# A change to a kernel

A Trainium2 kernel in raw Bass. Each change is traced through the code before it is run; then its result is given, and at the end why.

## The inputs

From the reference program:

~~~python
kernel_name = 'mk_decoder_postln_d1_seqx_r8_c48b53'
~~~

The reference program's inputs, by name, type and shape:

~~~text
x: float32 [64, 64, 256]
ctx_2048: float32 [64, 64, 256]
itok_BxS_0_1023: int32 [64, 64]
L0_attn_Wq: float32 [256, 2048]
L0_attn_Wk: float32 [256, 2048]
L0_attn_Wv: float32 [256, 2048]
L0_attn_Wproj: float32 [2048, 256]
L0_attn_q_rms_w: float32 [128]
L0_attn_k_rms_w: float32 [128]
L0_attn_subln_w: float32 [128]
L0_xattn_W_kvc: float32 [256, 64]
L0_xattn_W_dq: float32 [256, 96]
L0_xattn_W_uq: float32 [96, 2048]
L0_xattn_W_qr: float32 [96, 1024]
L0_xattn_W_uk: float32 [64, 2048]
L0_xattn_W_kr: float32 [64, 64]
L0_xattn_W_uv: float32 [64, 2048]
L0_xattn_W_o: float32 [2048, 256]
L0_ffn_w_gate: float32 [1024, 256]
L0_ffn_w_up: float32 [1024, 256]
L0_ffn_w_down: float32 [256, 1024]
~~~

## The kernel

This version passes the check below. Parts that the changes do not touch are left out, as marked.

~~~python
import concourse.bass as bass
from concourse import mybir
from concourse.alu_op_type import AluOpType as ALU
from contextlib import ExitStack
F32 = mybir.dt.float32
BF16 = mybir.dt.bfloat16
I32 = mybir.dt.int32
ACT = mybir.ActivationFunctionType
AX = mybir.AxisListType.X
P = 128
B, T, C = 64, 64, 256
TOK = B * T
H, D = 16, 128
CC = C // P
TILE = 512
NT = TOK // TILE
PB = TILE // P
HT = TILE // 2
NB = TOK // P
# ... lines 20 to 26 left out
NEG = -1e30
EXP_LN = "natural_log_exp_and_others"
LOOKBACK = 8
WCOLS = 3 * CC * D + C
MAGIC = 12582912.0
PASSES = ((0, 0), (0, 1), (1, 0))
def wait(eng, sem, count):
    if not isinstance(count, int) or count > 0:
        eng.wait_ge(sem, count)
# ... lines 36 to 39 left out
def slots(eng, slot, heads, inner=NT, lags=4, peel_last=False):
    last = heads * inner
    for j in range(inner):
        slot(0, j, j, lambda lag: lag <= j)
    looped = heads - 1 if peel_last else heads
    if looped > 1:
        with eng.Fori(1, looped) as h:
            for j in range(inner):
                slot(h, j, h * inner + j, lambda lag: True)
    for n in range(looped * inner, last):
        slot(heads - 1, n - looped * inner, n, lambda lag: True)
    for j in range(lags - 1):
        slot(heads, j, last + j, lambda lag: lag > j)
def at(tile, i):
    return tile[:, i] if isinstance(i, int) else tile[:, bass.ds(i, 1)].squeeze(1)
def build(nc, a, out):
    ctx = ExitStack()
    with ctx:
        def sem(name):
            return ctx.enter_context(nc.semaphore(name))
        def sb(name, shape, dt, where=ctx):
            return where.enter_context(nc.sbuf_tensor(name, shape, dt))
        X = sb("X", [P, NB, C], F32)
# ... lines 63 to 65 left out
        norm1, norm2 = (Norm(nc, X, eps_col, sem, sb, tag) for tag in ("ln1", "ln2"))
        with ExitStack() as part:
            self_attention(nc, a, X, norm1, ident, eps_col, late, sem, lambda n, s, d: sb(n, s, d, part), part)
        with ExitStack() as part:
            cross_attention(nc, a, X, norm1, norm2, ident, late, sem, lambda n, s, d: sb(n, s, d, part), part)
        with ExitStack() as part:
            feed_forward(nc, a, X, norm2, eps_col, ident, late, out, sem, lambda n, s, d: sb(n, s, d, part), part)
def self_attention(nc, a, X, norm, ident, eps_col, late, sem, sb, part):
# ... lines 74 to 77 left out
    bias = sb("bias", [P, H, T], F32)
# ... lines 79 to 92 left out
    def ps(name, n=TILE):
        return part.enter_context(nc.psum_tensor(name, [P, n], F32))
    qkssP, kP, svP, qyssP = ps("qkssP"), ps("kP"), ps("svP"), ps("qyssP")
    pyP, projP = ps("pyP", 2 * TILE), ps("projP", PB * C)
# ... lines 97 to 100 left out
    s_q, s_k, s_v, s_s, s_pt, s_y, s_proj = (sem("a_" + n) for n in ("q", "k", "v", "s", "pt", "y", "proj"))
# ... lines 102 to 107 left out
    s_bias, s_top, s_exp, s_eps, s_acc = (sem("a_" + n) for n in ("bias", "top", "exp", "eps", "acc"))
# ... lines 109 to 118 left out
    with nc.Block() as block:
        @block.sync
        def _(sp):
            xsrc = a["xT"].rearrange("(c p) t -> p c t", p=P)
            def load_x(i):
                sp.dma_start(x_stage[:, i % 2], xsrc[:, :, i * TILE:(i + 1) * TILE]).then_inc(s_xld[i % 2], 16)
            def load_w(h):
                sp.dma_start(w_stage[:, :], a["wqkvp"][h * P:(h + 1) * P, :] if isinstance(h, int)
# ... lines 127 to 129 left out
            for k, n in enumerate(("q_rms_w", "k_rms_w", "subln_w")):
                sp.dma_start(qkw[:, k:k + 1], a["L0_attn_" + n].rearrange("(p o) -> p o", o=1)).then_inc(s_const, 16)
            sp.dma_start(ident[:, :], a["ident"]).then_inc(s_const, 16)
            load_x(1)
            sp.dma_start(bias[:, :, :], a["bias"].rearrange("p (h n) -> p h n", h=H)).then_inc(s_biasld, 16)
            sp.wait_ge(s_wlo, 2)
            load_w(1)
            sp.wait_ge(s_xlo, 1)
            load_x(2)
            sp.dma_start(X[:, :, :], a["x"].rearrange("(n p) c -> p n c", p=P)).then_inc(s_xtok, 16)
            for i in range(3, NT):
                sp.wait_ge(s_xlo, i - 1)
                load_x(i)
            for dst, src, signal in late["loads"]:
                sp.dma_start(dst, src).then_inc(signal, 16)
            csrc = a["ctxT"].rearrange("(c p) t -> p c t", p=P)
            for i in range(2):
                sp.wait_ge(s_xlo, NT - 1 + i)
                sp.dma_start(x_stage[:, i % 2], csrc[:, :, i * TILE:(i + 1) * TILE]).then_inc(late["s_ctx"][i % 2], 16)
            with sp.Fori(2, H) as h:
                sp.wait_ge(s_wlo, 2 * h)
                load_w(h)
        @block.tensor
        def _(pe):
# ... lines 154 to 160 left out
            def row_square_sums(col, sq, low):
                last = None
                for b in range(PB):
                    for i, part_ in enumerate((high(sq, slice(None), b * P, (b + 1) * P), low[:, b * P:(b + 1) * P])):
                        last = nc.tensor.matmul(qyssP[:, col + b:col + b + 1], part_, ones[:, 0:1], start=(i == 0), stop=(i == 1))
                return last
            def slot(g, j, n, has):
                t, parity = j % NT, j // NT % 2
                tok = slice(t * TILE, (t + 1) * TILE)
# ... lines 170 to 197 left out
                if has(3):
                    wait(pe, s_yl, n - 2)
                    wait(pe, s_acc, n - 3)
                    for b in range(PB):
                        for i, (u, z) in enumerate(PASSES):
                            y_part = high(y, slice(None), b * P, (b + 1) * P) if u == 0 else yl[:, b * P:(b + 1) * P]
                            last = nc.tensor.matmul(projP[:, b * C:(b + 1) * C], y_part, W[:, (j - 3) // NT % 2, z, 3 * CC * D:],
                                                    start=(i == 0), stop=(i == 2))
                    last.then_inc(s_proj, 1)
                if has(0):
# ... lines 208 to 212 left out
                    for z in range(2):
                        for p in range(2):
                            cols = slice(p * HT, (p + 1) * HT)
                            last = nc.tensor.matmul(qkssP[p * T:(p + 1) * T, 0:HT], ones[:, :], k_sql[:, cols] if z else high(k_sq, slice(None), cols.start, cols.stop),
                                                    start=(z == 0), stop=(z == 1))
                    last.then_inc(s_kss, 1)
                if has(1):
# ... lines 220 to 225 left out
                    for i in range(PB):
                        for k, (u, z) in enumerate(PASSES):
                            for p in range(2):
                                own = slice(p * HT + i * T, p * HT + (i + 1) * T)
                                last = nc.tensor.matmul(svP[p * T:(p + 1) * T, i * T:(i + 1) * T], q_parts[u][:, own], k_parts[z][:, own],
                                                        start=(k == 0), stop=(k == 2))
                    last.then_inc(s_s, 1)
                if has(2):
# ... lines 234 to 237 left out
                    for m in range(PB // 2):
                        for p in range(2):
                            d = slice((2 * p + m) * D, (2 * p + m + 1) * D)
                            col = slice(m * P + p * T, m * P + (p + 1) * T)
                            for k, (u, z) in enumerate(PASSES):
                                for half in range(2):
                                    rows = slice(half * T, (half + 1) * T)
# ... lines 245 to 247 left out
                    last.then_inc(s_y, 1)
            pe.wait_ge(s_init, 1)
            pe.wait_ge(s_const, 4 * 16)
            slots(pe, slot, H // HL, STEPS, peel_last=True)
        @block.scalar
        def _(act):
# ... lines 254 to 256 left out
            def high_w(h, parity, part_):
                cols = slice(part_ * WP, (part_ + 1) * WP)
# ... lines 259 to 261 left out
            def slot(g, j, n, has):
                if has(3):
                    wait(act, s_y, n - 2)
# ... lines 265 to 276 left out
                if has(2):
                    wait(act, s_top, n - 1)
                    wait(act, s_pt, n - 2)
                    wait(act, s_eps, n - 2)
                    for b in range(PB):
                        last = nc.scalar.activation(probs[:, b, :], scores[:, b, :], ACT.Exp, bias=ntop[:, b:b + 1], accum_out=total[:, b:b + 1])
# ... lines 283 to 289 left out
                if has(1) or has(3):
                    cols = slice(0 if has(1) else PB, 2 * PB if has(3) else PB)
# ... lines 292 to 296 left out
                    nc.scalar.activation(r[:, cols], r[:, cols], ACT.Exp, scale=-0.5).then_inc(s_r, 1)
                if has(2):
                    wait(act, s_pt, n - 1)
                    wait(act, s_y, n - 2)
                    nc.scalar.activation(pth[:, :], pyP[:, 0:HT], ACT.Copy).then_inc(s_pte, 1)
                if has(0):
                    wait(act, s_s, n - 1)
                    nc.scalar.activation(kh[:, j % 2, :], kP[:, :], ACT.Copy, scale=qkw[:, 3:4]).then_inc(s_ke, 1)
                    wait(act, s_kss, n + 1)
                    wait(act, s_srk, n - 1)
                    nc.scalar.activation(rk[:, j % 2, :], qkssP[:, 0:HT], ACT.Ln, bias=eps_col[:, :], scale=1.0 / D).then_inc(s_kln, 1)
                    wait(act, s_kln, n + 1)
                    nc.scalar.activation(rk[:, j % 2, :], rk[:, j % 2, :], ACT.Exp, scale=-0.5).then_inc(s_rk, 1)
# ... lines 310 to 319 left out
            slots(act, slot, H // HL, STEPS, peel_last=True)
        @block.vector
        def _(dve):
            def low_x(i):
                dve.wait_ge(s_xhi, i + 1)
                nc.vector.tensor_tensor(xT[:, 1, :, i * TILE:(i + 1) * TILE], x_stage[:, i % 2], xT[:, 0, :, i * TILE:(i + 1) * TILE],
                                        ALU.subtract).then_inc(s_xlo, 1)
            def scale_w(h):
                wait(dve, s_wld, 16 * (h + 1))
                wp = w_stage[:, 3 * CC * D:]
                nc.vector.tensor_scalar(wp, wp, qkw[:, 2:3], None, ALU.mult).then_inc(s_wsc, 1)
            def mask_of(i):
                m = late["mask"][:, i * BT:(i + 1) * BT, :]
                dve.wait_ge(late["s_square"], 2 * i + 2)
                nc.vector.tensor_scalar(m, m, (LOOKBACK / 2) ** 2, NEG, ALU.is_gt, ALU.mult)
            def slot(g, j, n, has):
                if has(2):
                    row = at(bias, HL * g + (j - 2) // NT)
# ... lines 338 to 341 left out
                    nc.vector.tensor_tensor(svP[:, 0:HT], svP[:, 0:HT], rk[:, j % 2, :], ALU.mult).then_inc(s_srk, 1)
# ... lines 343 to 345 left out
                    for b in range(PB):
                        last = nc.vector.scalar_tensor_tensor(scores[:, b, :], svP[:, b * T:(b + 1) * T], r[:, b:b + 1], row, ALU.mult, ALU.add)
# ... lines 348 to 350 left out
                if has(4):
# ... lines 352 to 357 left out
                    for b in range(PB):
                        acc = X[:, jj * PB + b, :]
                        last = nc.vector.scalar_tensor_tensor(acc, projP[:, b * C:(b + 1) * C], r[:, PB + b:PB + b + 1], acc, ALU.mult, ALU.add)
# ... lines 361 to 365 left out
                if has(2):
                    wait(dve, s_exp, n - 1)
                    wait(dve, s_mean, n - 1)
                    nc.vector.scalar_tensor_tensor(eps_qy[:, j % 2, PB:2 * PB], total[:, :], EPS, total[:, :], ALU.mult, ALU.mult).then_inc(s_eps, 1)
                if has(0):
                    wait(dve, s_v, n + 1)
                    wait(dve, s_y, n - 3)
                    nc.vector.tensor_copy(v[:, j % 4, :], svP[:, :]).then_inc(s_ve, 1)
                if has(1) or has(3):
                    cols = slice(0 if has(1) else PB, 2 * PB if has(3) else PB)
                    if has(1):
                        wait(dve, s_qss, n)
                    if has(3):
                        wait(dve, s_yss, n - 2)
                        wait(dve, s_eps, n - 2)
                    wait(dve, s_rln, n - 1)
                    nc.vector.scalar_tensor_tensor(mean_sq[:, cols], qyssP[:, cols], 1.0 / D, eps_qy[:, (j - 3) % 2, cols],
                                                   ALU.mult, ALU.add).then_inc(s_mean, 1)
# ... lines 384 to 386 left out
                if has(2):
                    wait(dve, s_pte, n - 1)
                    wait(dve, s_y, n - 2)
                    nc.vector.tensor_tensor(ptl[:, :], pyP[:, 0:HT], pth[:, :], ALU.subtract).then_inc(s_ptl, 1)
                if has(0):
# ... lines 392 to 394 left out
                    nc.vector.scalar_tensor_tensor(kl[:, s, :], kP[:, :], qkw[:, 3:4], kh[:, s, :], ALU.mult, ALU.subtract).then_inc(s_kl, 1)
# ... lines 396 to 409 left out
            nc.vector.scalar_tensor_tensor(qkw[:, 3:4], qkw[:, 0:1], D ** -0.5, qkw[:, 1:2],
                                           ALU.mult, ALU.mult).then_inc(s_qkw, 1)
            scale_w(0)
            dve.wait_ge(s_qkw, 1)
            slots(dve, slot, H // HL, STEPS, lags=5, peel_last=True)
        @block.gpsimd
        def _(pool):
            def low_part(dst, src):
                return nc.gpsimd.tensor_tensor(dst[:, :], src[:, :], high(src, slice(None), 0, TILE), ALU.subtract)
            def low_w(h, parity, part_):
                cols = slice(part_ * WP, (part_ + 1) * WP)
                wait(pool, s_whi, 2 * h + part_ + 1)
                nc.gpsimd.tensor_tensor(W[:, parity, 1, cols], w_stage[:, cols], W[:, parity, 0, cols], ALU.subtract).then_inc(s_wlo, 1)
            def square_of_tile(i):
# ... lines 424 to 426 left out
                nc.gpsimd.tensor_tensor(m, segf[:, i * BT:(i + 1) * BT].unsqueeze(2).to_broadcast([P, BT, T]),
                                        keys[:, :].unsqueeze(1).to_broadcast([P, BT, T]), ALU.subtract).then_inc(s_square, 1)
                pool.wait_ge(s_square, 2 * i + 1)
                nc.gpsimd.tensor_tensor(m, m, m, ALU.mult).then_inc(s_square, 1)
            def slot(g, j, n, has):
# ... lines 432 to 438 left out
                if has(0):
# ... lines 440 to 447 left out
                    nc.gpsimd.tensor_tensor(ql[:, j % 2, :], q[:, j % 2, :], high_of(q, j % 2), ALU.subtract).then_inc(s_ql, 1)
                    wait(pool, s_ve, n + 1)
                    wait(pool, s_y, n - 3)
                    nc.gpsimd.tensor_tensor(vl[:, j % 4, :], v[:, j % 4, :], high_of(v, j % 4), ALU.subtract).then_inc(s_vl, 1)
# ... lines 452 to 458 left out
            slots(pool, slot, H // HL, STEPS, peel_last=True)
class Norm:
    def __init__(self, nc, X, eps_col, sem, sb, tag):
        self.nc, self.X, self.eps_col = nc, X, eps_col
        self.stats = sb(tag + "_stats", [P, NB, 6], F32)
        self.mean, self.var = sb(tag + "_mean", [P, NB], F32), sb(tag + "_var", [P, NB], F32)
        self.gap, self.rstd, self.shift = (sb(f"{tag}_{n}", [P, NB], F32) for n in ("gap", "rstd", "shift"))
        self.s_stats, self.s_small, self.s_ln, self.s_rstd, self.s_shift = (sem(f"{tag}_{n}") for n in ("stats", "small", "ln", "rstd", "shift"))
    def statistics(self, block):
        return self.nc.vector.bn_stats(at(self.stats, block), at(self.X, block)).then_inc(self.s_stats, 1)
    def moments(self, dve):
        nc, stats, mean, gap, var = self.nc, self.stats, self.mean, self.gap, self.var
        dve.wait_ge(self.s_stats, NB)
        nc.vector.tensor_tensor(mean[:, :], stats[:, :, 1], stats[:, :, 4], ALU.add).then_inc(self.s_small, 1)
        nc.vector.tensor_tensor(gap[:, :], stats[:, :, 1], stats[:, :, 4], ALU.subtract).then_inc(self.s_small, 1)
        nc.vector.tensor_tensor(var[:, :], stats[:, :, 2], stats[:, :, 5], ALU.add).then_inc(self.s_small, 1)
        dve.wait_ge(self.s_small, 3)
        nc.vector.tensor_scalar(mean[:, :], mean[:, :], 0.5, None, ALU.mult).then_inc(self.s_small, 1)
        nc.vector.scalar_tensor_tensor(gap[:, :], gap[:, :], 0.25, gap[:, :], ALU.mult, ALU.mult).then_inc(self.s_small, 1)
        dve.wait_ge(self.s_small, 5)
        nc.vector.scalar_tensor_tensor(var[:, :], var[:, :], 1.0 / C, gap[:, :], ALU.mult, ALU.add).then_inc(self.s_small, 1)
    def roots(self, act):
        act.wait_ge(self.s_small, 6)
        self.nc.scalar.activation(self.rstd[:, :], self.var[:, :], ACT.Ln, bias=self.eps_col[:, :]).then_inc(self.s_ln, 1)
        act.wait_ge(self.s_ln, 1)
        self.nc.scalar.activation(self.rstd[:, :], self.rstd[:, :], ACT.Exp, scale=-0.5).then_inc(self.s_rstd, 1)
    def shifts(self, dve):
        dve.wait_ge(self.s_rstd, 1)
        self.nc.vector.scalar_tensor_tensor(self.shift[:, :], self.mean[:, :], -1.0, self.rstd[:, :], ALU.mult, ALU.mult).then_inc(self.s_shift, 1)
    def by_vector(self, block):
        x = self.X[:, block, :]
        return self.nc.vector.tensor_scalar(x, x, self.mean[:, block:block + 1], self.rstd[:, block:block + 1], ALU.subtract, ALU.mult)
    def by_scalar(self, block):
        x = self.X[:, block, :]
        return self.nc.scalar.activation(x, x, ACT.Identity, bias=self.shift[:, block:block + 1], scale=self.rstd[:, block:block + 1])
def cross_weights(a, sem, sb):
    x_stage = sb("x_stage", [P, 2, CC, TILE], F32)
    okv = sb("okv", [P, H * (C + 2 * KVC)], F32)
    wo = okv[:, 0:H * C].rearrange("p (h n) -> p h n", h=H)
    ukT = okv[:, H * C:H * (C + KVC)].rearrange("p (h n) -> p h n", h=H)
    uvT = okv[:, H * (C + KVC):].rearrange("p (h n) -> p h n", h=H)
# ... lines 500 to 516 left out
def prepare_cross(nc, a, norm, ident, late, sem, own, qc, kh, KV, WQ, WB):
    X = norm.X
    wo, uqT, ukT, uvT, qr, qrs, dqf, kvf, wkr, tabs, stage = (late[n] for n in (
        "wo", "uqT", "ukT", "uvT", "qr", "qrs", "dqf", "kvf", "wkr", "tabs", "x_stage"))
    def tmp(name, shape, dt=F32):
        return own.enter_context(nc.sbuf_tensor(name, shape, dt))
    def ps(name, n=TILE):
        return own.enter_context(nc.psum_tensor(name, [P, n], F32))
# ... lines 525 to 538 left out
    GA, GB = TILE // (2 * KVC), TILE // C
# ... lines 540 to 553 left out
    with nc.Block() as block:
        @block.sync
        def _(sp):
            src = a["ctxT"].rearrange("(c p) t -> p c t", p=P)
            for i in range(2, NT):
                sp.wait_ge(s_clo, i - 1)
                sp.dma_start(stage[:, i % 2], src[:, :, i * TILE:(i + 1) * TILE]).then_inc(s_ctx[i % 2], 16)
        @block.tensor
        def _(pe):
            pe.wait_ge(s_ld, late["weights"])
            for k in range(SLOTS):
# ... lines 565 to 578 left out
                if 0 <= m < NT:
                    pe.wait_ge(s_norm, m + 1)
                    wait(pe, s_xlo, m)
                    for c in range(CC):
                        for b in range(PB):
                            last = nc.tensor.transpose(xtP[:, c * TILE + b * P:c * TILE + (b + 1) * P],
                                                       X[:, m * PB + b, c * P:(c + 1) * P], ident[:, :])
# ... lines 586 to 602 left out
                if k < len(folds):
                    kind, i = folds[k]
                    wait(pe, s_flo, k - 1)
                    for f in range(2 * (GA if kind == "A" else GB)):
# ... lines 607 to 609 left out
                        else:
                            h, rows = 2 * GB * i + f, KVC * (f % 2)
                            last = nc.tensor.matmul(foldP[k % 2][rows:rows + KVC, f // 2 * C:(f // 2 + 1) * C], uvT[:, h, :], wo[:, h, :], start=True, stop=True)
                    last.then_inc(s_fold, 1)
        @block.scalar
        def _(act):
            act.wait_ge(s_ld, late["weights"])
            norm.roots(act)
# ... lines 618 to 652 left out
        def _(dve):
            norm.moments(dve)
            dve.wait_ge(norm.s_rstd, 1)
            for k in range(SLOTS):
                t, e, m = k - 1, k - 2, k - LAG_X
                if 0 <= e < NT:
# ... lines 659 to 661 left out
                    nc.vector.tensor_tensor(turned[:, :].rearrange("p (b t) -> p b t", t=T), krP[:, :].rearrange("p (b t) -> p b t", t=T),
                                            tabs[:, 2, :].unsqueeze(1).to_broadcast([P, BT, T]), ALU.mult).then_inc(s_turn, 1)
# ... lines 664 to 667 left out
                if 0 <= e < NT:
                    dve.wait_ge(s_turn_lo, e + 1)
                    nc.vector.tensor_tensor(kf[R:P, e % 2, :], turned[0:R, :], turned_lo[:, :], ALU.add).then_inc(s_rope, 1)
                if 0 <= m - 1 < NT:
                    tok = slice((m - 1) * TILE, m * TILE)
                    dve.wait_ge(s_qhi, m)
                    nc.vector.tensor_tensor(qc[0:QC, 1, tok], qcP[0:QC, :], qc[0:QC, 0, tok], ALU.subtract).then_inc(s_qlo, 1)
                if 0 <= m < NT:
                    dve.wait_ge(s_xhi, m + 1)
                    nc.vector.tensor_tensor(x1T[:, m % 2, 1], xtP[:, :].rearrange("p (c t) -> p c t", c=CC), x1T[:, m % 2, 0], ALU.subtract).then_inc(s_xlo, 1)
                if k < len(folds):
                    dve.wait_ge(s_fhi, k + 1)
                    nc.vector.tensor_tensor(fold_dst(k, 1), fold_src(k), fold_dst(k, 0), ALU.subtract).then_inc(s_flo, 1)
        @block.gpsimd
        def _(pool):
# ... lines 683 to 689 left out
            for k in range(SLOTS):
                e = k - 2
                if k < NT:
                    pool.wait_ge(s_chi, k + 1)
                    nc.gpsimd.tensor_tensor(ctxT[:, k % 2, 1], stage[:, k % 2], ctxT[:, k % 2, 0], ALU.subtract).then_inc(s_clo, 1)
                for i in plain_of_slot.get(k, ()):
                    src, dst = plain[i]
                    pool.wait_ge(s_phi, i + 1)
                    nc.gpsimd.tensor_tensor(dst(1), src, dst(0), ALU.subtract).then_inc(s_plo, 1)
                if 0 <= e < NT:
                    pool.wait_ge(s_khi, e + 1)
                    nc.gpsimd.tensor_tensor(kh[:, 1, e * TILE:(e + 1) * TILE], kf[:, e % 2, :], kh[:, 0, e * TILE:(e + 1) * TILE], ALU.subtract).then_inc(s_klo, 1)
# ... lines 702 to 707 left out
def cross_attention(nc, a, X, norm, next_norm, ident, late, sem, sb, part):
    qc = sb("qc", [P, 2, TOK], BF16)
    kh = sb("kh", [P, 2, TOK], BF16)
    KV = sb("KV", [P, NB, P], F32)
    WQ = sb("WQ", [P, 2, HP, 3, P], BF16)
    WB = sb("WB", [P, 2, HP, C], BF16)
    tabs, mask = late["tabs"], late["mask"]
    with ExitStack() as own:
        prepare_cross(nc, a, norm, ident, late, sem, own, qc, kh, KV, WQ, WB)
# ... lines 717 to 725 left out
    def ps(name, n=TILE):
        return part.enter_context(nc.psum_tensor(name, [P, n], F32))
    qP = [ps("xq0"), ps("xq1"), ps("xq2")]
    sP, ptP, oP = ps("xsP"), ps("xptP"), ps("xoP")
    projP = ps("xprojP", PB * C)
    s_q, s_s, s_pt, s_o, s_proj = (sem("c_" + n) for n in ("q", "s", "pt", "o", "proj"))
    s_lat, s_rot, s_qh, s_ql, s_bias, s_top, s_exp, s_inv, s_norm = (sem("c_" + n) for n in ("lat", "rot", "qh", "ql", "bias", "top", "exp", "inv", "norm"))
    s_pte, s_oe, s_ol, s_acc = (sem("c_" + n) for n in ("pte", "oe", "ol", "acc"))
    with nc.Block() as block:
        @block.sync
        def _(sp):
            for k, name in enumerate(("wgT", "wuT", "wdT")):
# ... lines 738 to 740 left out
                sp.dma_start(dst, src).then_inc(late["s_ffn"], 16)
        @block.tensor
        def _(pe):
            def slot(g, j, n, has):
                if has(2):
# ... lines 746 to 749 left out
                    for b in range(BT):
                        key = slice(jj * TILE + b * T, jj * TILE + (b + 1) * T)
# ... lines 752 to 776 left out
                if has(5):
# ... lines 778 to 780 left out
                    for b in range(PB):
                        for i, (u, z) in enumerate(PASSES):
                            o_part = high(oT, slice(None), b * P, (b + 1) * P) if u == 0 else oTl[:, b * P:(b + 1) * P]
                            last = nc.tensor.matmul(projP[:, b * C:(b + 1) * C], o_part, wb[z], start=(i == 0), stop=(i == 2))
                    last.then_inc(s_proj, 1)
            slots(pe, slot, HP, lags=7)
        @block.scalar
        def _(act):
            def slot(g, j, n, has):
# ... lines 790 to 798 left out
                if has(0):
                    wait(act, s_q, 3 * n + 1)
                    wait(act, s_s, n - 1)
                    for i in range(2):
                        last = nc.scalar.activation(qh[0:KVC, j % 2, :, i, :], qP[0][i * KVC:(i + 1) * KVC, :].rearrange("p (b t) -> p b t", b=BT),
                                                    ACT.Copy, scale=SCALE)
                    last.then_inc(s_lat, 1)
                if has(2):
# ... lines 807 to 810 left out
                    for b in range(BT):
                        last = nc.scalar.activation(probs[:, s, b, :], scores[:, b, :], ACT.Exp, bias=ntop[:, b:b + 1], accum_out=total[:, b:b + 1])
# ... lines 813 to 826 left out
            slots(act, slot, HP, lags=7)
        @block.vector
        def _(dve):
            def slot(g, j, n, has):
# ... lines 831 to 834 left out
                if has(6):
                    acc = X[:, ((j - 6) % NT) * PB:((j - 6) % NT + 1) * PB, :]
                    wait(dve, s_proj, n - 5)
                    wait(dve, s_acc, n - 6)
                    nc.vector.tensor_tensor(acc, projP[:, :].rearrange("p (b c) -> p b c", b=PB), acc, ALU.add).then_inc(s_acc, 1)
# ... lines 840 to 844 left out
                if has(2):
# ... lines 846 to 848 left out
                    nc.vector.tensor_tensor(scores[:, :, :], sP[:, :].rearrange("p (b s) -> p b s", b=BT), mask[:, jj * BT:(jj + 1) * BT, :], ALU.add).then_inc(s_bias, 1)
                    wait(dve, s_bias, n - 1)
                    nc.vector.tensor_reduce(ntop[:, :], scores[:, :, :], AX, ALU.max, negate=True).then_inc(s_top, 1)
                if has(0):
                    wait(dve, s_qh, n)
                    for k in range(2):
                        wait(dve, s_q, 3 * n + 2 + k)
                        last = nc.vector.tensor_tensor(turn[:, k], qP[1 + k][:, :].rearrange("p (b t) -> p b t", b=BT),
                                                       tabs[:, k, :].unsqueeze(1).to_broadcast([P, BT, T]), ALU.mult)
# ... lines 858 to 860 left out
                    for i in range(2):
                        rows = slice(i * R, (i + 1) * R)
                        last = nc.vector.tensor_tensor(qh[KVC:P, j % 2, :, i, :], turn[rows, 0], turn[rows, 1], ALU.add)
                    last.then_inc(s_qh, 1)
            slots(dve, slot, HP, lags=7)
        @block.gpsimd
        def _(pool):
            def slot(g, j, n, has):
                if has(3):
                    wait(pool, s_inv, n - 2)
                    p_ = probs[:, (j - 3) % 2]
                    nc.gpsimd.tensor_tensor(p_, p_, inv[:, :].unsqueeze(2).to_broadcast([P, BT, T]), ALU.mult).then_inc(s_norm, 1)
                if has(5):
                    wait(pool, s_oe, n - 4)
                    wait(pool, s_proj, n - 5)
                    nc.gpsimd.tensor_tensor(oTl[:, :], oT[:, :], high(oT, slice(None), 0, TILE), ALU.subtract).then_inc(s_ol, 1)
                if has(1):
# ... lines 878 to 882 left out
                    nc.gpsimd.tensor_tensor(qhl[:, s, :], flat, flat.bitcast(BF16)[:, 1::2], ALU.subtract).then_inc(s_ql, 1)
            slots(pool, slot, HP, lags=7)
def feed_forward(nc, a, X, norm, eps_col, ident, late, out, sem, sb, part):
    stats = sb("ln3_stats", [P, NB, 6], F32)
    wg, wu, wd = sb("wg", [P, CC, DFF], BF16), sb("wu", [P, CC, DFF], BF16), sb("wd", [P, FC, C], BF16)
    xqT = sb("xqT", [P, CC, TOK], BF16)
    wsc = sb("wsc", [P, 3], F32)
    xsc = sb("xsc", [P, NB], F32)
    gsc, usc = sb("gsc", [P, NB], F32), sb("usc", [P, NB], F32)
    magic = sb("magic", [P, 1], F32)
    with ExitStack() as own:
        def tmp(name, shape, dt=F32):
            return own.enter_context(nc.sbuf_tensor(name, shape, dt))
# ... lines 896 to 899 left out
        winv, xinv = tmp("winv", [P, 3]), tmp("xinv", [P, NB])
        xs = tmp("xs", [P, 2, PB, C])
        sumP = own.enter_context(nc.psum_tensor("wsumP", [P, TILE], F32))
        tP = [own.enter_context(nc.psum_tensor(f"xqP{i}", [P, CC * TILE], F32)) for i in range(2)]
        s_ones, s_sum, s_wsc, s_winv, s_wm, s_wr, s_wdone = (sem("q_" + n) for n in ("ones", "sum", "wsc", "winv", "wm", "wr", "wdone"))
        s_norm, s_max, s_sc, s_inv, s_xs, s_t, s_te = (sem("q_" + n) for n in ("norm", "max", "sc", "inv", "xs", "t", "te"))
        WEIGHTS_AT = 0
        with nc.Block() as block:
            @block.scalar
            def _(act):
                norm.roots(act)
                nc.scalar.preload_act_table_set("sigmoid_and_others")
                act.wait_ge(s_ones, 1)
                for m in range(NT + 1):
                    if m < NT:
                        act.wait_ge(s_inv, m + 1)
                        wait(act, s_t, m - 1)
                        for b in range(PB):
                            n = m * PB + b
                            last = nc.scalar.activation(xs[:, m % 2, b, :], X[:, n, :], ACT.Identity, bias=magic[:, :], scale=xinv[:, n:n + 1])
                        last.then_inc(s_xs, 1)
                    if m >= 1:
                        act.wait_ge(s_t, m)
                        nc.scalar.activation(xqT[:, :, (m - 1) * TILE:m * TILE], tP[(m - 1) % 2][:, :].rearrange("p (c t) -> p c t", c=CC),
                                             ACT.Copy, bias=-MAGIC).then_inc(s_te, 1)
                    k = m - WEIGHTS_AT
                    if 0 <= k < 3:
                        act.wait_ge(s_winv, 1)
                        nc.scalar.activation(wf[k], wf[k], ACT.Identity, bias=magic[:, :], scale=winv[:, k:k + 1]).then_inc(s_wm, 1)
            @block.vector
            def _(dve):
                nc.vector.memset(ones[:, :], 1.0)
                nc.vector.memset(magic[:, :], MAGIC).then_inc(s_ones, 1)
                norm.moments(dve)
                dve.wait_ge(norm.s_rstd, 1)
                for m in range(NT):
                    blocks = slice(m * PB, (m + 1) * PB)
                    for b in range(PB):
                        last = norm.by_vector(m * PB + b)
                    last.then_inc(s_norm, 1)
                    dve.wait_ge(s_norm, m + 1)
                    nc.vector.tensor_reduce(xsc[:, blocks], X[:, blocks, :], AX, ALU.max, apply_absolute_value=True).then_inc(s_max, 1)
                    dve.wait_ge(s_max, m + 1)
                    nc.vector.tensor_scalar(xsc[:, blocks], xsc[:, blocks], EPS, 1.0 / 127.0, ALU.max, ALU.mult).then_inc(s_sc, 1)
                    dve.wait_ge(s_sc, m + 1)
                    nc.vector.reciprocal(xinv[:, blocks], xsc[:, blocks]).then_inc(s_inv, 1)
                    if m == 0:
                        dve.wait_ge(s_sum, 1)
                        nc.vector.tensor_scalar(wsc[:, :], sumP[:, 0:3], 1.0 / (C * DFF), EPS, ALU.mult, ALU.add).then_inc(s_wsc, 1)
                        dve.wait_ge(s_wsc, 1)
                        nc.vector.reciprocal(winv[:, :], wsc[:, :]).then_inc(s_winv, 1)
                    k = m - WEIGHTS_AT - 1
                    if 0 <= k < 3:
                        dve.wait_ge(s_wm, k + 1)
                        nc.vector.tensor_scalar(wf[k], wf[k], MAGIC, 1.0, ALU.subtract, ALU.min).then_inc(s_wr, 1)
                        dve.wait_ge(s_wr, k + 1)
                        nc.vector.tensor_scalar(wq[k], wf[k], -1.0, None, ALU.max).then_inc(s_wdone, 1)
                nc.vector.tensor_scalar(gsc[:, :], xsc[:, :], wsc[:, 0:1], None, ALU.mult)
                nc.vector.tensor_scalar(usc[:, :], xsc[:, :], wsc[:, 1:2], None, ALU.mult)
            @block.tensor
            def _(pe):
                pe.wait_ge(s_ones, 1)
                nc.tensor.matmul(sumP[:, 0:3], ones[:, :], late["w_sums"][:, :], start=True, stop=True).then_inc(s_sum, 1)
                for m in range(NT):
                    pe.wait_ge(s_xs, m + 1)
                    wait(pe, s_te, m - 1)
                    for c in range(CC):
                        for b in range(PB):
                            last = nc.tensor.transpose(tP[m % 2][:, c * TILE + b * P:c * TILE + (b + 1) * P],
                                                       xs[:, m % 2, b, c * P:(c + 1) * P], ident[:, :])
                    last.then_inc(s_t, 1)
    sig, hs = sb("sig", [P, 2, DFF], F32), sb("hs", [P, 2, DFF], F32)
    hm = sb("hm", [P, 2, DFF], F32)
    hqT = sb("hqT", [P, 2, DFF], BF16)
    ds = sb("ds", [P, 2, C], F32)
    hsc, hinv, dsc = sb("hsc", [P, NB], F32), sb("hinv", [P, NB], F32), sb("dsc", [P, NB], F32)
    gP, uP, tP = (part.enter_context(nc.psum_tensor(n, [P, DFF], F32)) for n in ("gP", "uP", "hmP"))
    dP = [part.enter_context(nc.psum_tensor(n, [P, TILE], F32)) for n in ("dP0", "dP1")]
    s_g, s_u, s_t, s_dn = (sem("f_" + n) for n in ("g", "u", "t", "dn"))
    s_sig, s_h, s_max, s_sc, s_inv, s_dsc, s_hm, s_te, s_ds, s_y = (sem("f_" + n) for n in (
# ... lines 980 to 995 stand in the diff
            def slot(n, has):
                if has(0):
                    for w, dst, free, ready in ((wg, gP, s_sig, s_g), (wu, uP, s_h, s_u)):
                        wait(pe, free, n)
                        for f in range(DFF // TILE):
                            for c in range(CC):
                                last = nc.tensor.matmul(dst[:, f * TILE:(f + 1) * TILE], xqT[:, c, n * P:(n + 1) * P], w[:, c, f * TILE:(f + 1) * TILE],
                                                        start=(c == 0), stop=(c == CC - 1))
                        last.then_inc(ready, 1)
# ... lines 1005 to 1011 stand in the diff
                if has(2):
                    e = n - 2
                    wait(pe, s_hm, e + 1)
                    wait(pe, s_te, e)
                    for f in range(FC):
                        last = nc.tensor.transpose(tP[:, f * P:(f + 1) * P], hm[:, e % 2, f * P:(f + 1) * P], ident[:, :])
                    last.then_inc(s_t, 1)
            blocks(slot, 3)
        @block.scalar
        def _(act):
            def slot(n, has):
                if has(0):
# ... lines 1024 to 1030 stand in the diff
                    wait(act, s_y, e - 1)
                    nc.scalar.activation(ds[:, e % 2, :], dP[e % 2][:, 0:C], ACT.Copy, scale=dsc[:, e:e + 1]).then_inc(s_ds, 1)
                if has(2):
                    e = n - 2
# ... lines 1035 to 1051 stand in the diff
                    nc.gpsimd.tensor_tensor(x, ds[:, e % 2, :], x, ALU.add).then_inc(s_y, 1)
                if has(0):
# ... lines 1054 to 1074 stand in the diff
        def _(dve):
            def slot(n, has):
                if has(0):
                    wait(dve, s_sig, n + 1)
                    wait(dve, s_u, n + 1)
                    wait(dve, s_hm, n - 1)
                    nc.vector.scalar_tensor_tensor(hs[:, n % 2, :], uP[:, :], usc[:, n:n + 1], sig[:, n % 2, :],
                                                   ALU.mult, ALU.mult).then_inc(s_h, 1)
                    wait(dve, s_h, n + 1)
                    nc.vector.tensor_reduce(hsc[:, n:n + 1], hs[:, n % 2, :], AX, ALU.max, apply_absolute_value=True).then_inc(s_max, 1)
                    wait(dve, s_max, n + 1)
                    nc.vector.tensor_scalar(hsc[:, n:n + 1], hsc[:, n:n + 1], EPS, 1.0 / 127.0, ALU.max, ALU.mult).then_inc(s_sc, 1)
                    wait(dve, s_sc, n + 1)
                    nc.vector.reciprocal(hinv[:, n:n + 1], hsc[:, n:n + 1]).then_inc(s_inv, 1)
# ... lines 1089 to 1102 stand in the diff
    slopes = np.array([2.0 ** (-8.0 * (h + 1) / H) for h in range(H)])
    bias = np.where(dist[:, None, :] >= 0, -dist[:, None, :] * slopes[None, :, None], NEG).reshape(P, H * T)
    half = R // 2
    freq = 1.0 / 10000.0 ** (np.arange(half) / half)
    ang = (np.arange(T)[:, None] * freq).T
    cos, sin = np.concatenate([np.cos(ang)] * 2), np.concatenate([-np.sin(ang), np.sin(ang)])
    rope = np.concatenate([np.tile(cos * SCALE, (2, 1)), np.tile(sin * SCALE, (2, 1)), np.concatenate([cos, sin])], axis=1)
    keys = np.tile(np.arange(T) + LOOKBACK / 2, (P, 1))
    return {"ident": np.eye(P, dtype=np.float32), "bias": bias.astype(np.float32),
            "rope": rope.astype(np.float32), "keys": keys.astype(np.float32)}
def kernel(**inputs):
    import numpy as np
    import concourse.bacc as bacc
    from concourse.bass_utils import run_bass_kernel_spmd
    nc = bacc.Bacc("TRN2", target_bir_lowering=False, num_devices=1)
    x = np.asarray(inputs["x"])
    halves = x.reshape(NT, PB, 2, T, C).transpose(0, 2, 1, 3, 4).reshape(TOK, C)
    arrays = {"x": x.reshape(TOK, C), "xT": halves.T,
              "ctxT": np.asarray(inputs["ctx_2048"]).reshape(TOK, C).T,
              "segT": np.asarray(inputs["itok_BxS_0_1023"]).T}
    heads = [np.asarray(inputs["L0_attn_" + n]).reshape(CC, P, H, D).transpose(2, 1, 0, 3).reshape(H, P, CC * D) for n in ("Wq", "Wk", "Wv")]
    arrays["wqkvp"] = np.concatenate(heads + [np.asarray(inputs["L0_attn_Wproj"]).reshape(H, D, C)], axis=2).reshape(H * P, WCOLS)
    for name in ("L0_attn_q_rms_w", "L0_attn_k_rms_w",
                 "L0_attn_subln_w", "L0_xattn_W_dq", "L0_xattn_W_kvc", "L0_xattn_W_o", "L0_xattn_W_qr"):
        arrays[name] = np.asarray(inputs[name])
    swap = np.concatenate([np.arange(R // 2, R), np.arange(R // 2)])
    W_qr, W_kr = np.asarray(inputs["L0_xattn_W_qr"]), np.asarray(inputs["L0_xattn_W_kr"])
    arrays["qrs"] = W_qr.reshape(QC, H, R)[:, :, swap].reshape(QC, H * R)
    arrays["wkr"] = np.concatenate([W_kr, W_kr[:, swap]], axis=1)
    for short, name in (("uqT", "L0_xattn_W_uq"), ("ukT", "L0_xattn_W_uk"), ("uvT", "L0_xattn_W_uv"),
                        ("wgT", "L0_ffn_w_gate"), ("wuT", "L0_ffn_w_up"), ("wdT", "L0_ffn_w_down")):
        arrays[short] = np.asarray(inputs[name]).T
    arrays.update(constants())
    arrays = {n: np.ascontiguousarray(v) for n, v in arrays.items()}
    a = {n: nc.dram_tensor("in_" + n, v.shape, mybir.dt.from_np(v.dtype), kind="ExternalInput").ap() for n, v in arrays.items()}
    out = nc.dram_tensor("out", (TOK, C), F32, kind="ExternalOutput").ap()
    build(nc, a, out)
    r = run_bass_kernel_spmd(nc, [{"in_" + n: v for n, v in arrays.items()}], core_ids=[0])
    return r.results[0]["out"].reshape(B, T, C)
~~~

## The check

Each version is built for the chip and then run in the instruction-level simulator with its race detector on. The run must end, and the outputs must be finite and agree with the reference within bounds. A version can fail by a data race, a semaphore race, a deadlock, NaN or inf, wrong values, a read of memory that it has not written, or a refusal by the build. The simulator fills memory that was never written with NaN and refuses most reads of bytes that still belong to an earlier tile.

## Change 1, to the kernel above

~~~diff
--- before.py
+++ after.py
@@ -980,16 +980,15 @@
         "sig", "h", "max", "sc", "inv", "dsc", "hm", "te", "ds", "y"))
     s_stats, s_mom, s_rstd, s_normed, s_out = (sem("f_" + n) for n in ("stats", "mom", "rstd", "normed", "out"))
     GROUP = 4
-    NG = NB // GROUP
+    groups = [slice(i, i + GROUP) for i in range(0, NB - GROUP, GROUP)] + [slice(NB - GROUP, NB - 1), slice(NB - 1, NB)]
+    NG, MAIN, LATE = len(groups), NB - GROUP, NB - 3
     moments = sb("ln3_moments", [P, NB, 2], F32)
-    rstd, power = sb("ln3_rstd", [P, NB], F32), sb("ln3_power", [P, GROUP], F32)
-    s_eps, s_power = sem("f_eps"), sem("f_power")
+    rstd, shift, power = sb("ln3_rstd", [P, NB], F32), sb("ln3_shift", [P, NB], F32), sb("ln3_power", [P, GROUP], F32)
+    s_eps, s_power, s_neg, s_shift = sem("f_eps"), sem("f_power"), sem("f_neg"), sem("f_shift")
+    s_by_act = sem("f_byact")
     def blocks(slot, lags):
         for n in range(NB + lags):
             slot(n, lambda lag: 0 <= n - lag < NB)
-    def normalise(eng, i):
-        x = X[:, i, :]
-        return eng.tensor_scalar(x, x, moments[:, i, 0:1], rstd[:, i:i + 1], ALU.subtract, ALU.mult)
     with nc.Block() as block:
         @block.tensor
         def _(pe):
@@ -1005,7 +1004,8 @@
                 if has(3):
                     e = n - 3
                     wait(pe, s_te, e + 1)
-                    wait(pe, s_ds, e - 1)
+                    wait(pe, s_ds, min(e - 1, LATE))
+                    wait(pe, s_y, e - 1 if e - 2 >= LATE else 0)
                     for f in range(FC):
                         last = nc.tensor.matmul(dP[e % 2][:, 0:C], hqT[:, e % 2, f * P:(f + 1) * P], wd[:, f, :], start=(f == 0), stop=(f == FC - 1))
                     last.then_inc(s_dn, 1)
@@ -1024,7 +1024,7 @@
                     wait(act, s_g, n + 1)
                     wait(act, s_h, n - 1)
                     nc.scalar.activation(sig[:, n % 2, :], gP[:, :], ACT.Sigmoid, scale=gsc[:, n:n + 1]).then_inc(s_sig, 1)
-                if has(3):
+                if has(3) and n - 3 < LATE:
                     e = n - 3
                     wait(act, s_dn, e + 1)
                     wait(act, s_dsc, e + 1)
@@ -1035,17 +1035,27 @@
                     wait(act, s_t, e + 1)
                     wait(act, s_dn, e - 1)
                     nc.scalar.activation(hqT[:, e % 2, :], tP[:, :], ACT.Copy, bias=-MAGIC).then_inc(s_te, 1)
-            blocks(slot, 3)
+                if has(8) and n - 8 < MAIN:
+                    e = n - 8
+                    x = X[:, e, :]
+                    wait(act, s_shift, e // GROUP + 1)
+                    nc.scalar.activation(x, x, ACT.Identity, bias=shift[:, e:e + 1], scale=rstd[:, e:e + 1]).then_inc(s_by_act, 1)
+            blocks(slot, 4)
         @block.gpsimd
         def _(pool):
             def roots(m):
-                own = slice(m * GROUP, (m + 1) * GROUP)
-                wait(pool, s_mom, (m + 1) * GROUP)
+                own = groups[m]
+                wait(pool, s_mom, own.stop)
                 nc.gpsimd.tensor_scalar(rstd[:, own], moments[:, own, 1], EPS, None, ALU.add).then_inc(s_eps, 1)
                 wait(pool, s_eps, m + 1)
-                nc.gpsimd.tensor_tensor(rstd[:, own], rstd[:, own], power[:, :], ALU.pow).then_inc(s_rstd, 1)
+                nc.gpsimd.tensor_tensor(rstd[:, own], rstd[:, own], power[:, 0:own.stop - own.start], ALU.pow).then_inc(s_rstd, 1)
+                if own.stop <= MAIN:
+                    nc.gpsimd.tensor_scalar(shift[:, own], moments[:, own, 0], -1.0, None, ALU.mult).then_inc(s_neg, 1)
+                    wait(pool, s_neg, m + 1)
+                    wait(pool, s_rstd, m + 1)
+                    nc.gpsimd.tensor_tensor(shift[:, own], shift[:, own], rstd[:, own], ALU.mult).then_inc(s_shift, 1)
             def slot(n, has):
-                if has(3):
+                if has(3) and n - 3 < LATE:
                     e = n - 3
                     wait(pool, s_ds, e + 1)
                     x = X[:, e, :]
@@ -1054,21 +1064,20 @@
                     wait(pool, s_inv, n + 1)
                     wait(pool, s_t, n - 1)
                     nc.gpsimd.tensor_scalar(hm[:, n % 2, :], hs[:, n % 2, :], hinv[:, n:n + 1], MAGIC, ALU.mult, ALU.add).then_inc(s_hm, 1)
-                if has(4) and (n - 4) % GROUP == GROUP - 1:
-                    roots((n - 4) // GROUP)
-                if has(7) and n - 7 < NB - GROUP:
-                    e = n - 7
-                    wait(pool, s_rstd, e // GROUP + 1)
-                    normalise(nc.gpsimd, e).then_inc(s_normed, 1)
+                for m in range(NG):
+                    if n - 4 == groups[m].stop - 1:
+                        roots(m)
             nc.gpsimd.memset(power[:, :], -0.5).then_inc(s_power, 1)
             pool.wait_ge(s_power, 1)
             blocks(slot, 4)
         @block.sync
         def _(sp):
             dst = out.rearrange("(n p) c -> p n c", p=P)
-            for m in range(NG):
-                own = slice(m * GROUP, (m + 1) * GROUP)
-                sp.wait_ge(s_normed, (m + 1) * GROUP)
+            for own in groups:
+                if own.stop <= MAIN:
+                    sp.wait_ge(s_by_act, own.stop)
+                else:
+                    sp.wait_ge(s_normed, own.stop - MAIN)
                 sp.dma_start(dst[:, own, :], X[:, own, :]).then_inc(s_out, 16)
             sp.wait_ge(s_out, 16 * NG)
         @block.vector
@@ -1089,14 +1098,23 @@
                     nc.vector.tensor_scalar(dsc[:, n:n + 1], hsc[:, n:n + 1], wsc[:, 2:3], None, ALU.mult).then_inc(s_dsc, 1)
                 if has(3):
                     e = n - 3
+                    if e >= LATE:
+                        x = X[:, e, :]
+                        wait(dve, s_dn, e + 1)
+                        wait(dve, s_dsc, e + 1)
+                        wait(dve, s_y, e)
+                        nc.vector.scalar_tensor_tensor(x, dP[e % 2][:, 0:C], dsc[:, e:e + 1], x, ALU.mult, ALU.add).then_inc(s_y, 1)
                     wait(dve, s_y, e + 1)
                     nc.vector.bn_stats(stats[:, e, :], X[:, e, :]).then_inc(s_stats, 1)
                     wait(dve, s_stats, e + 1)
                     nc.vector.bn_aggr(moments[:, e, :], stats[:, e, :]).then_inc(s_mom, 1)
             blocks(slot, 3)
-            dve.wait_ge(s_rstd, NG)
-            for i in range(NB - GROUP, NB):
-                normalise(nc.vector, i).then_inc(s_normed, 1)
+            for m in (NG - 2, NG - 1):
+                own = groups[m]
+                dve.wait_ge(s_rstd, m + 1)
+                for i in range(own.start, own.stop):
+                    x = X[:, i, :]
+                    nc.vector.tensor_scalar(x, x, moments[:, i, 0:1], rstd[:, i:i + 1], ALU.subtract, ALU.mult).then_inc(s_normed, 1)
 def constants():
     import numpy as np
     dist = (np.arange(P)[:, None] % T) - np.arange(T)[None, :]
~~~

### Trace

1. Hunks in order.
- Setup: `groups` replaces equal groups; `NG, MAIN, LATE`; a new SBUF tile `shift`; new semaphores `s_neg`, `s_shift`, `s_by_act`; `normalise` is removed.
- PE: the wait guarding `dP[e % 2]` becomes `s_ds` capped at LATE plus an `s_y` wait.
- ACT, first hunk: `ds` is written only for e < LATE.
- ACT, second hunk: a lag-8 in-place Identity on `X[:, e, :]`, and four lags instead of three.
- Pool: `roots` uses uneven groups and computes `shift`; the add into X stops at LATE; the lag-7 normalise is gone.
- SP: waits on `s_by_act` or `s_normed` per group.
- DVE: adds the late blocks straight from `dP`, then normalises the last two groups.

2. Constants. TOK = 4096, P = 128, so NB = 32 and GROUP = 4. `range(0, 28, 4)` gives seven slices ending at 4, 8, ..., 28. Then come 28:31 and 31:32. So NG = 9, MAIN = 28, LATE = 29. Every block lies in exactly one group.

3. Does PE overwrite a `dP` bank that is still being read? For e = 2, the wait is `s_ds` ≥ 1, which is block 0's read. For e = 29, `s_ds` ≥ 28 covers block 27 on dP1. For e = 30, `min(29, 29)` = 29 covers block 28 on dP0, whose reader is still ACT. For e = 31, the previous occupant of dP1 is block 29, read by DVE. There `e - 2 >= LATE` holds and the wait is `s_y` ≥ 30. Block 29's DVE add raises `s_y` from 29 to 30. Both banks are protected, and while PE fills dP0 for 30 DVE may read only dP1, which is another tensor in another bank.

4. `s_y` now has two incrementing engines; can a wait be met by the wrong increments? Pool increments for e = 0..28, 29 in total. DVE's first increment sits behind `wait(dve, s_y, e)` with e = 29, so all of Pool's have arrived. Its next ones wait for 30 and 31, and each is followed by `wait(dve, s_y, e + 1)`. ACT's waits `s_y` ≥ e - 1 reach 27 at most, all in Pool's range. PE's 30 is reachable only by DVE's block 29. The values have one meaning each.

5. DVE's late add, e = 29 at n = 32. It waits for `s_dn` ≥ 30, `s_dsc` ≥ 30 and `s_y` ≥ 29. `dsc[:, 29:30]` was written in slot 29, and the `s_dsc` wait completes it. Its operands are one PSUM tensor, one `[P, 1]` scalar and one SBUF tensor, with SBUF output. The Trainium skill's PSUM page allows VectorE one tensor input from PSUM, and there is one here. X block 29 was last written in the preceding nc.Block sections, as for the Pool adds. The following `bn_stats` waits for `s_y` ≥ 30, so the same-engine read after write is covered by a semaphore rather than by queue order.

6. Is `ds` read where no longer written? ACT writes it for e < 29, and Pool reads it under the same condition `n - 3 < LATE`. Pool's last `wait(pool, s_ds, e + 1)` is 29, and `s_ds` ends at 29. PE's cap is 29 too. No wait asks for an increment that was taken away.

7. `roots` in Pool. The loop fires when n - 4 = stop - 1: n = 7 for m = 0, n = 31 for m = 6, n = 34 for m = 7 and n = 35 for m = 8. `blocks(slot, 4)` gives n = 0..35, so all nine run, in order. `s_mom` waits are 4, ..., 28, 31, 32, and DVE makes 32 increments. `s_eps` and `s_rstd` rise once per group, so m + 1 is exact. `power[:, 0:3]` and `power[:, 0:1]` match `rstd[:, own]` of 3 columns and 1 column. `power` is filled by the memset and waited on before the slots.

8. `shift` for m = 0..6: the negated mean increments `s_neg`, then Pool waits for `s_neg` ≥ m + 1 and `s_rstd` ≥ m + 1, then multiplies. The Pool work is all in SBUF. Formula: shift = -mean · rstd, and ACT yields x · rstd + shift, which equals (x - mean) · rstd. The sign is right. `moments[:, own, 0]` is the mean, as the old subtraction used it, and index 1 the variance.

9. ACT's lag 8. `blocks(slot, 4)` ends at n = 35, which gives e = 27, so e = 0..27 all run, 28 increments. The wait is e // 4 + 1: block 0 at n = 8 wants 1, block 24 at n = 32 wants 7, block 27 wants 7. The total of `s_shift` is 7. Does the in-place write collide with `bn_stats`' read of the same block? `bn_aggr` waits for `s_stats`, raises `s_mom`, `roots` waits on it, and `s_shift` follows. That chain also covers Pool's add through `s_y`. `rstd` is complete because the shift multiply waited for `s_rstd`. The `[P, 1]` bias and scale are ordinary ACT operands.

10. The table: Sigmoid, Copy and Identity now share this phase. By the Trainium skill's ScalarE page, cheap functions are in every set, and Identity already ran under `sigmoid_and_others` in the first Block of this function.

11. Could ACT's new wait close a cycle? At n = 8 ACT waits for roots(0), the last act of Pool slot 7. Pool slot 7 needs `s_ds` 5 (ACT slot 7), `s_inv` 8 (DVE slot 7, fed by ACT's `sig` of slot 7 and PE's uP) and `s_t` 6 (PE slot 7). PE slot 7 needs `s_te` 5 from ACT slot 6. `s_mom` 4 comes from DVE slot 6. All lie ahead of ACT's slot-8 wait in its own queue. At n = 32, roots(6) sits in Pool slot 31 and needs `s_mom` 28 from DVE slot 30, again earlier.

12. Does the tail close? DVE slot 32 needs `s_dn` 30 (PE slot 32) and `s_y` 29 (Pool slot 31). PE slot 34 needs `s_y` 30 (DVE slot 32). Pool slot 34 wants `s_mom` 31 (DVE slot 33), slot 35 wants 32 (DVE slot 34). DVE's tail then waits for `s_rstd` 8 and 9. The direction is always forward.

13. Output. SP waits for `s_by_act` 4..28, then `s_normed` 3 and 4. DVE increments `s_normed` three times for 28..30 and once for 31, and Pool no longer does. The DMA of 28:31 may overlap DVE's write of block 31, but the columns are disjoint. The final wait is 16 · 9 = 144, equal to nine DMAs.

14. Space: `shift` adds 128 bytes per partition; three semaphores are added under unused names. The full semaphore list is partly left out, and nothing printed approaches 256, the number on the core, of which some are reserved.

15. Weighing: no fault was found. The riskiest access is PE's write of dP1 for block 31 against DVE's read for block 29, closed by `wait(pe, s_y, e - 1 if e - 2 >= LATE else 0)`. Next is the two-engine use of `s_y`, closed by `wait(dve, s_y, e)`. The forecast is that the version passes.

Verdict before the run: it passes the check (chance of passing: 92 in 100).

### Result

The version passed the check. It also gave the right result on a Trainium2 chip.

## Why change 1 passed

A near version deadlocked:

~~~text
DeadlockException: Deadlock detected!
simulate(): machine quiescent with 5 timeline(s) still parked — deadlock:
  The program has branches, so an instruction said to be still to come may never run.
  Core 0: SP is stuck at I-34521 (DMACopy, kernel.py:1081): f_byact (Sem248) is 27 and must be >= 28. Everything found on this core that adds to it has run; ACT I-34285 (Activation, kernel.py:1042) is the last in program order.
  Core 0: PL is stuck at I-35039 (EventSemaphore, just after kernel.py:1051): barrier_Pool_Activation_PE_DVE_SP_gather (Sem96) is 3 and must be >= 4. SP I-35036 (Drain, just after kernel.py:1081) would add 1, but comes 4 instructions after I-34521, where SP is stuck.
[cut]
~~~

From that version to this one:

~~~diff
--- before.py
+++ after.py
@@ -1041,5 +1041,5 @@
                     wait(act, s_shift, e // GROUP + 1)
                     nc.scalar.activation(x, x, ACT.Identity, bias=shift[:, e:e + 1], scale=rstd[:, e:e + 1]).then_inc(s_by_act, 1)
-            blocks(slot, 3)
+            blocks(slot, 4)
         @block.gpsimd
         def _(pool):
~~~

The easiest place to break was the length of ACT's slot loop. The new in-place Identity runs under `if has(8) and n - 8 < MAIN:`. `MAIN = NB - GROUP` is 28, so its last block is 27, reached at n = 35. `blocks` runs `range(NB + lags)`. With `blocks(slot, 4)`, n ends at 35, so blocks 0 to 27 all run and `s_by_act` ends at 28. SP's last wait for a main group, `sp.wait_ge(s_by_act, own.stop)`, asks for exactly 28.

The near version differs only in `blocks(slot, 3)`. There n ends at 34 and only 27 increments are made. Its message says this: SP is stuck at I-34521, `f_byact` "is 27 and must be >= 28", and everything found that adds to it has run. Pool's stop at the closing barrier only follows from SP's. The rule that a wait needs as many increments as it names comes from the code's counts, and the message confirms it.

The new operands are ordered too. ACT waits for `s_shift` at `e // GROUP + 1`. Pool makes that increment only after the group's `s_mom`, `s_neg` and `s_rstd` waits, so the statistics and `rstd` are complete before X is rewritten.

The trace in hindsight. The forecast was right. Step 9 decided it: "ends at n = 35, which gives e = 27", 28 increments against the wait of 28, which is the count the near version misses by one. Steps 11 and 12 rightly show that the waits run forward.

Step 14 is weak: "nothing printed approaches 256" rested on left-out lines, as it says the list is partly left out. The near version's message prints `f_byact` as Sem248, close to the 256 hardware semaphores the Trainium skill's overview gives. The passing build settles that the semaphores and the added tile fit. The passing simulator run and the separate right result on the chip settle those two outcomes. Step 15 ranks other accesses as riskiest and leaves out the loop length. The other recounted numbers agree.

To carry over. When work is moved to another engine's slot loop at a greater lag, compute the last n that the loop reaches and compare the increments made with the largest value waited for, here 28.
